# A change to a kernel

A Trainium2 kernel in Tile for eight cores. Each change is traced through the code before it is run; then its result is given, and at the end why.

## The inputs

From the reference program:

~~~python
kernel_name = 'mk_seq_preln_d1_jaxref_r8_c4ad2c'
~~~

The reference program's inputs, by name, type and shape, before any split over the cores:

~~~text
L0_attn_x: bfloat16 [8, 512, 128]
L0_attn_Wq: bfloat16 [128, 16, 64]
L0_attn_bq: bfloat16 [16, 64]
L0_attn_Wk: bfloat16 [128, 16, 64]
L0_attn_bk: bfloat16 [16, 64]
L0_attn_Wv: bfloat16 [128, 16, 64]
L0_attn_bv: bfloat16 [16, 64]
L0_attn_Wo: bfloat16 [16, 64, 128]
L0_attn_bo: bfloat16 [128]
L0_attn_gamma: bfloat16 [128]
L0_attn_beta: bfloat16 [128]
L0_ffn_router_w: bfloat16 [64, 128]
L0_ffn_e_bias: bfloat16 [64]
L0_ffn_Wg: bfloat16 [64, 128, 64]
L0_ffn_Wu: bfloat16 [64, 128, 64]
L0_ffn_Wd: bfloat16 [64, 64, 128]
L0_ffn_SWg: bfloat16 [128, 128]
L0_ffn_SWu: bfloat16 [128, 128]
L0_ffn_SWd: bfloat16 [128, 128]
~~~

## The kernel

This version passes the check below.

~~~python
import concourse.bass as bass
import concourse.tile as tile
from concourse import mybir
BF = mybir.dt.bfloat16
F32 = mybir.dt.float32
FH = mybir.dt.float16
I32 = mybir.dt.int32
ALU = mybir.AluOpType
AF = mybir.ActivationFunctionType
AX = mybir.AxisListType
ET = mybir.EngineType
def input_shard_spec():
    return {"L0_attn_x": (("core_a", "core_b", "hbm"), None, None)}
def kernel(tc, ins, outs):
    nc = tc.nc
    out = outs[0]
    I = {k[3:]: v for k, v in ins.items()}
    with tc.tile_pool(name="const", bufs=1) as const, tc.tile_pool(name="work", bufs=1) as work, \
            tc.tile_pool(name="rot", bufs=2) as rot:
        body(tc, nc, I, out, const, work, rot)
def body(tc, nc, I, out, const, work, rot):
    V_, S_, P_, T_ = nc.vector, nc.scalar, nc.gpsimd, nc.tensor
    order = [None]
    def ordered(*engines):
        if order[0]:
            order[0].__exit__(None, None, None)
        order[0] = tc.manual_schedule(engines=set(engines)) if engines else None
        if engines:
            order[0].__enter__()
    ordered(ET.PE, ET.Activation, ET.DVE, ET.Pool)
    def load(name, shape, src, eng=nc.sync):
        t = const.tile(shape, BF, name=name)
        eng.dma_start(out=t[:], in_=src)
        return t
    xt = load("xt", [128, 4, 128], I["attn_x"].rearrange("b (p t) d -> p (b t) d", t=4))
    wk = load("wk", [128, 1024], I["attn_Wk"].rearrange("d h k -> d (h k)"))
    wq = load("wq", [128, 1024], I["attn_Wq"].rearrange("d h k -> d (h k)"))
    bstk = const.tile([24, 128], BF, name="bstk")
    for n, nm in enumerate(("attn_bq", "attn_bk", "attn_bv")):
        nc.sync.dma_start(out=bstk[8 * n:8 * n + 8, :], in_=I[nm].rearrange("(c h) k -> c (h k)", h=2))
    wv = load("wv", [128, 1024], I["attn_Wv"].rearrange("d h k -> d (h k)"))
    bc = {}
    for nm, n in (("attn_bo", 128), ("attn_beta", 128), ("attn_gamma", 128), ("ffn_e_bias", 64)):
        bc[nm] = load("bc_" + nm, [128, n], I[nm][:].partition_broadcast(128))
    wo = load("wo", [128, 8, 128], I["attn_Wo"].rearrange("(c h) k d -> (h k) c d", h=2))
    rwn = load("rwn", [64, 128], I["ffn_router_w"][:, :])
    sg = load("sg", [128, 128], I["ffn_SWg"][:, :])
    su = load("su", [128, 128], I["ffn_SWu"][:, :])
    sd = load("sd", [128, 128], I["ffn_SWd"][:, :])
    wg = const.tile([128, 64, 64], BF, name="wg")
    wu = const.tile([128, 64, 64], BF, name="wu")
    wd = const.tile([128, 32, 128], BF, name="wd")
    for q in range(4):
        e = slice(16 * q, 16 * q + 16)
        nc.sync.dma_start(out=wg[:, e, :], in_=I["ffn_Wg"][e].rearrange("e h i -> h e i"))
        nc.sync.dma_start(out=wu[:, e, :], in_=I["ffn_Wu"][e].rearrange("e h i -> h e i"))
        nc.sync.dma_start(out=wd[:, 8 * q:8 * q + 8, :], in_=I["ffn_Wd"][e].rearrange("(c e) i h -> (e i) c h", e=2))
    mhalf = const.tile([128, 4], F32, name="mhalf")
    V_.memset(mhalf[:], -0.5)
    ones = const.tile([128, 1], BF, name="ones")
    V_.memset(ones[:], 1.0)
    zero = const.tile([128, 512], BF, name="zero")
    V_.memset(zero[:], 0.0)
    pre = const.tile([128, 2], F32, name="pre")
    eps1 = const.tile([128, 1], F32, name="eps1")
    V_.memset(eps1[:], 1e-5)
    S_.activation(out=pre[:, 0:1], in_=eps1[:], func=AF.Sqrt)
    ident = const.tile([128, 128], BF, name="ident")
    P_.memset(ident[:], 0.0)
    P_.affine_select(out=ident[:], in_=ident[:], compare_op=ALU.not_equal, fill=1.0, base=0,
                     pattern=[[-1, 128]], channel_multiplier=1)
    identh = const.tile([128, 128], FH, name="identh")
    P_.tensor_copy(out=identh[:], in_=ident[:])
    V = [[const.tile([128, 8, 65], FH, name=f"V{s}{n}") for n in range(2)] for s in range(4)]
    for s in range(4):
        for n in range(2):
            P_.memset(V[s][n][:, :, 64:65], 1.0)
    identf = const.tile([128, 128], F32, name="identf")
    P_.tensor_copy(out=identf[:], in_=ident[:])
    def stats(src, nt, nm):
        st = work.tile([128, nt, 6], F32, name="st_" + nm)
        mv = work.tile([128, nt, 2], F32, name="mv_" + nm)
        for t in range(nt):
            V_.bn_stats(out=st[:, t, :], in_=src[:, t, :])
        for t in range(nt):
            V_.bn_aggr(out=mv[:, t, :], in_=st[:, t, :])
        return mv
    def rsqrt(mv, nt, eps, nm):
        v, rs = (work.tile([128, nt], F32, name=f"{k}_{nm}") for k in ("nv", "rs"))
        P_.tensor_scalar(out=v[:], in0=mv[:, :, 1], scalar1=eps, scalar2=None, op0=ALU.add)
        P_.tensor_tensor(out=rs[:], in0=v[:], in1=mhalf[:, 0:nt], op=ALU.pow)
        return rs
    ps_cm = tc.psum_pool(name="ps", bufs=1)
    ps = ps_cm.__enter__()
    SINGLES = ("p0", "p1", "o", "t")
    def bank(tag, shape, dt):
        return ps.tile(shape, dt, tag=tag, name="ps_" + tag)
    warm = bank("S0", [128, 2, 512], F32)
    def fill(n):
        for _ in range(n):
            T_.matmul(warm[:, 0, :], lhsT=zero[:, 0:128], rhs=zero[:], start=True, stop=True)
    fill(8)
    pb = bank("p0", [128, 512], BF)
    T_.transpose(pb[:, 0:24], bstk[:], ident[0:24, 0:24])
    bT = const.tile([128, 24], F32, name="bT")
    h = const.tile([128, 4, 128], FH, name="h")
    hT = const.tile([128, 512], FH, name="hT")
    st0, mv0 = work.tile([128, 4, 6], F32, name="st_x"), work.tile([128, 4, 2], F32, name="mv_x")
    sd0, rs0 = (work.tile([128, 4], F32, name=k) for k in ("sd0", "rs0"))
    def ln_stats(t):
        V_.bn_stats(out=st0[:, t, :], in_=xt[:, t, :])
    def ln_aggr(u):
        for t in (2 * u, 2 * u + 1):
            V_.bn_aggr(out=mv0[:, t, :], in_=st0[:, t, :])
        S_.activation(out=sd0[:, 2 * u:2 * u + 2], in_=mv0[:, 2 * u:2 * u + 2, 1], func=AF.Sqrt, bias=eps1[:])
    def ln_recip(u):
        V_.reciprocal(out=rs0[:, 2 * u:2 * u + 2], in_=sd0[:, 2 * u:2 * u + 2])
    def ln_h(t):
        V_.tensor_scalar(out=h[:, t, :], in0=xt[:, t, :], scalar1=mv0[:, t, 0:1], scalar2=rs0[:, t:t + 1],
                         op0=ALU.subtract, op1=ALU.mult)
    ln_stats(0)
    ln_stats(1)
    ln_aggr(0)
    ln_stats(2)
    ln_stats(3)
    ln_recip(0)
    ln_aggr(1)
    S_.activation(out=pre[:, 1:2], in_=eps1[:], func=AF.Exp)
    ln_h(0)
    ln_h(1)
    phA = bank("t", [128, 256], FH)
    for t in range(2):
        T_.transpose(phA[:, 128 * t:128 * t + 128], h[:, t, :], identh[:])
    fill(1)
    ln_recip(1)
    V_.tensor_copy(out=bT[:], in_=pb[:, 0:24])
    ln_h(2)
    V_.tensor_copy(out=hT[:, 0:256], in_=phA[:])
    ln_h(3)
    rwT = const.tile([128, 64], F32, name="rwT")
    hb = const.tile([128, 4, 128], F32, name="hb")
    for t in range(4):
        P_.tensor_scalar(out=hb[:, t, :], in0=xt[:, t, :], scalar1=mv0[:, t, 0:1], scalar2=rs0[:, t:t + 1],
                         op0=ALU.subtract, op1=ALU.mult)
    P_.tensor_tensor(out=hb[:], in0=hb[:], in1=bc["attn_bo"][:].unsqueeze(1).to_broadcast([128, 4, 128]), op=ALU.add)
    eb2 = const.tile([128, 64], F32, name="eb2")
    P_.tensor_scalar(out=eb2[:], in0=bc["ffn_e_bias"][:], scalar1=2.0, scalar2=1.0, op0=ALU.mult, op1=ALU.add)
    xb = const.tile([128, 4, 128], F32, name="xb")
    P_.tensor_tensor(out=xb[:], in0=xt[:], in1=bc["attn_beta"][:].unsqueeze(1).to_broadcast([128, 4, 128]), op=ALU.add)
    K, Q = ([const.tile([128, 512], FH, name=f"{k}{j}") for j in range(8)] for k in "KQ")
    ctxT = [[const.tile([128, 256], FH, name=f"ctxT{u}{j}") for j in range(8)] for u in range(2)]
    rden = const.tile([128, 16, 4], F32, name="rden")
    x1 = [const.tile([128, 2, 128], F32, name=f"x1{u}") for u in range(2)]
    h2T = [const.tile([128, 256], BF, name=f"h2T{u}") for u in range(2)]
    dcos = [nc.dram_tensor(f"dco{u}", [64, 256], BF) for u in range(2)]
    cb = [const.tile([128, 32, 256], BF, name=f"cb{u}") for u in range(2)]
    fin = [const.tile([128, 256], BF, name=f"fin{u}") for u in range(2)]
    every = [const.tile([128, 8, 256], BF, name=f"every{u}") for u in range(2)]
    flag = const.tile([1, 1], I32, name="flag")
    counts = const.tile([128, 8, 1], F32, name="counts")
    ops = []
    byname = {}
    tiles = {}
    left = {}
    class Op:
        def __init__(self, name, prio, opts, fn, deps, need, uses, ring, mode, at):
            self.name, self.prio, self.opts, self.fn, self.deps = name, prio, opts, fn, deps
            self.need, self.uses, self.ring, self.mode, self.at = need, uses, ring, mode, at
            self.end = self.eng = None
    def op(name, prio, opts, fn, deps=(), need=None, uses=(), ring=None, mode=0, at=0.0):
        o = Op(name, prio, opts, fn, list(deps), need, list(uses) + ([need[0]] if need else []), ring, mode, at)
        ops.append(o)
        byname[name] = o
    def ln_tail():
        def mm(e):
            p = tiles["phB"] = bank(tiles["phB"], [128, 256], FH)
            for t in range(2):
                T_.transpose(p[:, 128 * t:128 * t + 128], h[:, 2 + t, :], identh[:])
        op("hTm", -90, {"PE": 0.11}, mm, need=("phB", "one"), at=14.0)
        op("hTB", -90, {"DVE": 0.2, "ACT": 0.264}, lambda e: (S_.copy if e == "ACT" else V_.tensor_copy)(
            out=hT[:, 256:512], in_=tiles["phB"][:]), ["hTm"], uses=["phB"])
    def proj(nm, w, bcol, j, out, cols, rhs, prio, opts, deps=()):
        def mm(e):
            t = bank(tiles[nm], [128, 512], F32)
            tiles[nm] = t
            T_.matmul(t[:, 0:cols], lhsT=w[:, 128 * j:128 * j + 128], rhs=rhs, start=True, stop=True)
        def ev(e):
            o = out()
            if e == "ACT":
                S_.activation(out=o, in_=tiles[nm][:, 0:cols], func=AF.Identity, bias=bT[:, bcol:bcol + 1])
            else:
                V_.tensor_scalar(out=o, in0=tiles[nm][:, 0:cols], scalar1=bT[:, bcol:bcol + 1], scalar2=None, op0=ALU.add)
        op(nm + "m", prio, {"PE": cols * 0.00052}, mm, deps, need=(nm, "one"), at=13.75)
        return ev
    def kproj(j, half=None):
        c = slice(0, 512) if half is None else slice(256 * half, 256 * half + 256)
        n, nm = c.stop - c.start, f"K{j}" + ("" if half is None else "ab"[half])
        ev = proj(nm, wk, 8 + j, j, lambda: K[j][:, c], n, hT[:, c], 2 * j - 3, None, [] if half == 0 else ["hTB"])
        op(nm, 2 * j - 3, {"DVE": 0.66, "ACT": 0.57} if half is None else {"DVE": 0.39, "ACT": 0.36}, ev, [nm + "m"], uses=[nm])
    def qproj(u, j):
        c = slice(0, 512) if u is None else slice(256 * u, 256 * u + 256)
        n, p = c.stop - c.start, 2 * j - 3 + 16 * (u or 0)
        nm = f"Q{'' if u is None else u}{j}"
        ev = proj(nm, wq, j, j, lambda: Q[j][:, c], n, hT[:, c], p, None, [] if u == 0 else ["hTB"])
        op(nm, p, {"DVE": 0.66, "ACT": 0.57} if u is None else {"DVE": 0.39}, ev, [nm + "m"], uses=[nm])
    def vproj(s, n):
        nm = f"V{s}{n}"
        def mm(e):
            t = bank(tiles[nm], [128, 512], F32)
            tiles[nm] = t
            T_.matmul(t[:], lhsT=hT[:, 128 * s:128 * s + 128], rhs=wv[:, 512 * n:512 * n + 512], start=True, stop=True)
        def ev(e):
            o, i = V[s][n][:, :, 0:64], tiles[nm][:].rearrange("p (h k) -> p h k", k=64)
            S_.copy(out=o, in_=i) if e == "ACT" else V_.tensor_copy(out=o, in_=i)
        prio = 8 if n else 1.5
        op(nm + "m", prio, {"PE": 0.27}, mm, ["hTB"] if s > 1 else [], need=(nm, "one"), at=14.2)
        op(nm, prio + 0.1, {"ACT": 0.48, "DVE": 0.6}, ev, [nm + "m"], uses=[nm])
    def scores(m):
        u, j, sp = m // 16, (m % 16) // 2, m % 2
        def mm(e):
            t = tiles[f"s{m}"] = bank(tiles[f"s{m}"], [128, 2, 512], F32)
            for s in range(2):
                for a in range(2):
                    T_.matmul(t[:, a, 256 * s:256 * s + 256],
                              lhsT=K[j][64 * a:64 * a + 64, 128 * (2 * sp + s):128 * (2 * sp + s) + 128],
                              rhs=Q[j][64 * a:64 * a + 64, 256 * u:256 * u + 256], start=True, stop=True)
        def ex(e):
            p = tiles["P", m] = rot.tile([128, 2, 2, 256], BF, tag="P", bufs=11, name="P")
            S_.activation(out=p[:].rearrange("p a s q -> p a (s q)"), in_=tiles[f"s{m}"][:], func=AF.Exp, scale=0.125)
        op(f"s{m}", m - 50, {"PE": 0.55}, mm, [f"K{j}" if j else f"K0{'ab'[sp]}", f"Q{u if j < 2 else ''}{j}"] + ([f"s{m-1}"] if m else []), need=(f"s{m}", "two"), mode=1)
        op(f"e{m}", m - 50, {"ACT": 0.905}, ex, [f"s{m}"] + ([f"e{m-1}"] if m else []), uses=[f"s{m}"], ring=(f"P{m}", "P", 11))
    def pv(u, j):
        nm = f"po{u}{j}"
        def mm(e):
            po = tiles[nm] = bank(tiles[nm], [128, 2, 2, 65], F32)
            for a in range(2):
                for qt in range(2):
                    for s in range(4):
                        T_.matmul(po[:, a, qt, :], lhsT=tiles["P", 16 * u + 2 * j + s // 2][:, a, s % 2, 128 * qt:128 * qt + 128],
                                  rhs=V[s][j // 4][:, (2 * j + a) % 8, :], start=(s == 0), stop=(s == 3))
        r = rden[:, 8 * u + j, :].rearrange("p (a q) -> p a q", a=2)
        m = 16 * u + 2 * j + 2 if j < 6 else 10 if u == 0 else -100 if j == 7 else 20
        def rc(e):
            V_.reciprocal(out=r, in_=tiles[nm][:, :, :, 64])
        def ml(e):
            c = tiles["ctx", u, j] = rot.tile([128, 2, 2, 64], FH, tag="ctx", bufs=5, name="ctx")
            V_.tensor_tensor(out=c[:].rearrange("p t a k -> p a t k"), in0=tiles[nm][:, :, :, 0:64],
                             in1=r.unsqueeze(3).to_broadcast([128, 2, 2, 64]), op=ALU.mult)
        def tr(e):
            pt = tiles[f"pt{u}{j}"] = bank(tiles[f"pt{u}{j}"], [128, 256], FH)
            for qt in range(2):
                T_.transpose(pt[:, 128 * qt:128 * qt + 128], tiles["ctx", u, j][:, qt, :, :].rearrange("p h k -> p (h k)"), identh[:])
        def ev(e):
            V_.tensor_scalar(out=ctxT[u][j][:], in0=tiles[f"pt{u}{j}"][:], scalar1=bT[:, 16 + j:17 + j], scalar2=None, op0=ALU.add)
        op(f"pv{u}{j}", m, {"PE": 0.56}, mm, [f"e{16*u+2*j}", f"e{16*u+2*j+1}"] + [f"V{s}{j//4}" for s in range(4)], need=(nm, "one"),
           uses=[f"P{16*u+2*j}", f"P{16*u+2*j+1}"])
        op(f"rc{u}{j}", m, {"DVE": 0.09}, rc, [f"pv{u}{j}"], uses=[nm])
        op(f"ml{u}{j}", m, {"DVE": 0.335}, ml, [f"rc{u}{j}"], uses=[nm], ring=(f"c{u}{j}", "ctx", 5))
        op(f"tr{u}{j}", m + 1, {"PE": 0.14}, tr, [f"ml{u}{j}"], need=(f"pt{u}{j}", "one"), uses=[f"c{u}{j}"])
        op(f"ct{u}{j}", m + 1, {"DVE": 0.26}, ev, [f"tr{u}{j}"], uses=[f"pt{u}{j}"])
        def wom(e):
            if j == 0:
                tiles[f"pa{u}"] = bank(tiles[f"pa{u}"], [128, 2, 128], F32)
            for qt in range(2):
                T_.matmul(tiles[f"pa{u}"][:, qt, :], lhsT=ctxT[u][j][:, 128 * qt:128 * qt + 128], rhs=wo[:, j, :],
                          start=(j == 0 and qt == 0), stop=(j == 7), skip_group_check=True)
        op(f"wo{u}{j}", 16 * u + 16.5 if j < 7 else m, {"PE": 0.14}, wom, [f"ct{u}{j}"] + ([f"wo{u}{j-1}"] if j else [f"ct{u}5"]),
           need=(f"pa{u}", "one") if j == 0 else None, uses=[f"pa{u}"])
    def rwt():
        def mm(e):
            tiles["rw"] = bank(tiles["rw"], [128, 64], BF)
            T_.transpose(tiles["rw"][:], rwn[:], ident[0:64, 0:64])
        op("rwm", 9, {"PE": 0.05}, mm, need=("rw", "one"), at=20.0)
        op("rw", 9, {"DVE": 0.13}, lambda e: V_.tensor_copy(out=rwT[:], in_=tiles["rw"][:]), ["rwm"], uses=["rw"])
    def chain(u):
        y, h2, sig, sfc = (work.tile([128, 2, n], F32, name=f"{k}{u}") for k, n in (("y", 128), ("h2", 128), ("sig", 64), ("sfc", 64)))
        h2F = work.tile([128, 256], F32, name=f"h2F{u}")
        coef = work.tile([128, 2, 64], BF, name=f"coef{u}")
        cT = work.tile([64, 256], BF, name=f"cT{u}")
        TT = V_.tensor_tensor
        tl = lambda nm, *shape: work.tile([128, *shape], F32, name=f"{nm}{u}")
        S = sfc[:].rearrange("p t (g e) -> p (t g) e", e=8)
        m16, gs, m8, gr = tl("m16", 16, 8), tl("gs", 2, 12), tl("m8", 2, 8), tl("gr", 2, 12)
        msk, rep, m8b, cu, cs = tl("msk", 2, 64), tl("rep", 2, 64), tl("m8b", 2, 8), tl("cu", 2, 64), tl("cs", 2)
        st, mv, nv, rs = ([tl(f"{k}{i}", 2, n) for i in range(2)] for k, n in (("bst", 6), ("bmv", 2), ("bnv", 1), ("brs", 1)))
        P_.memset(gs[:, :, 8:12], -1e30)
        V_.memset(m8[:, :, 4:8], -1e30)
        last, prio = [f"wo{u}7"], [18.0]
        X = lambda nm: f"{nm}.{u}"
        PT, PL, PC = X("PT"), X("PL"), X("PC")
        def step(nm, eng, cost, fn, deps=None, **kw):
            prio[0] = 12
            op(X(nm), prio[0] if u == 0 else -100, {eng: cost} if isinstance(eng, str) else eng, fn, [X(d) for d in deps] if deps else list(last), **kw)
            last[:] = [X(nm)]
        def each(f):
            def g(e):
                for t in range(2):
                    f(t)
            return g
        def norm(i, src, eps):
            step(f"st{i}", "DVE", 0.41, each(lambda t: V_.bn_stats(out=st[i][:, t, :], in_=src[:, t, :])))
            step(f"ag{i}", "DVE", 0.2, each(lambda t: V_.bn_aggr(out=mv[i][:, t, :], in_=st[i][:, t, :])))
            def f(e):
                P_.tensor_scalar(out=nv[i][:, :, 0], in0=mv[i][:, :, 1], scalar1=eps, scalar2=None, op0=ALU.add)
                P_.tensor_tensor(out=rs[i][:, :, 0], in0=nv[i][:, :, 0], in1=mhalf[:, 0:2], op=ALU.pow)
            step(f"n{i}", "POOL", 0.95, f)
        step("y", "DVE", 0.335, lambda e: TT(out=y[:], in0=tiles[f"pa{u}"][:], in1=hb[:, 2 * u:2 * u + 2, :], op=ALU.add), uses=[f"pa{u}"])
        norm(0, y, 1e-3)
        step("xa", "DVE", 0.53, each(lambda t: V_.scalar_tensor_tensor(
            out=x1[u][:, t, :], in0=y[:, t, :], scalar=mv[0][:, t, 0:1], in1=bc["attn_gamma"][:],
            op0=ALU.subtract, op1=ALU.mult)), deps=["ag0"])
        step("xc", "DVE", 0.53, each(lambda t: V_.scalar_tensor_tensor(
            out=x1[u][:, t, :], in0=x1[u][:, t, :], scalar=rs[0][:, t, 0:1], in1=xb[:, 2 * u + t, :],
            op0=ALU.mult, op1=ALU.add)), deps=["xa", "n0"])
        norm(1, x1[u], 1e-5)
        for t in range(2):
            step(f"h{t}", "DVE", 0.256, lambda e, t=t: V_.tensor_scalar(
                out=h2[:, t, :], in0=x1[u][:, t, :], scalar1=mv[1][:, t, 0:1], scalar2=rs[1][:, t, 0:1],
                op0=ALU.subtract, op1=ALU.mult), deps=["n1"])
        def ht(t):
            def f(e):
                if t == 0:
                    tiles[PT] = bank(tiles[PT], [128, 256], F32)
                T_.transpose(tiles[PT][:, 128 * t:128 * t + 128], h2[:, t, :], identf[:])
            return f
        for t in range(2):
            step(f"ht{t}", "PE", 0.27, ht(t), deps=["h0"] if t == 0 else ["h1", "ht0"], need=(PT, "one") if t == 0 else None, uses=[PT])
        step("hc", "DVE", 0.331, lambda e: V_.tensor_copy(out=h2F[:], in_=tiles[PT][:]), uses=[PT])
        if u == 0:
            step("hT", "POOL", 0.34, lambda e: P_.tensor_copy(out=h2T[u][:], in_=h2F[:]))
        else:
            step("hT", "ACT", 0.264, lambda e: S_.copy(out=h2T[u][:], in_=tiles[PT][:]), deps=["ht1", "hc"], uses=[PT])
        def lg(e):
            tiles[PL] = bank(tiles[PL], [128, 2, 64], F32)
            for t in range(2):
                T_.matmul(tiles[PL][:, t, :], lhsT=h2F[:, 128 * t:128 * t + 128], rhs=rwT[:], start=True, stop=True)
        step("lg", "PE", 0.28, lg, deps=["hc"], need=(PL, "one"))
        byname[X("lg")].deps.append("rw")
        step("th", "ACT", 0.16, lambda e: S_.activation(out=sig[:], in_=tiles[PL][:], func=AF.Tanh, scale=0.5), uses=[PL])
        step("sf", "DVE", 0.2, lambda e: TT(out=sfc[:], in0=sig[:], in1=eb2[:].unsqueeze(1).to_broadcast([128, 2, 64]), op=ALU.add))
        step("sg", "POOL", 0.26, lambda e: P_.tensor_scalar(out=sig[:], in0=sig[:], scalar1=0.5, scalar2=0.5, op0=ALU.mult, op1=ALU.add))
        def t8(k):
            def f(e):
                for g in range(4 * k, 4 * k + 4):
                    V_.max(out=m16[:, g, :], in_=S[:, g, :])
            return f
        for k in range(4):
            step(f"t{k}", "DVE", 0.308, t8(k), deps=[f"t{k-1}"] if k else ["sf"])
        step("gs", "DVE", 0.085, lambda e: TT(out=gs[:, :, 0:8], in0=m16[:, :, 0].rearrange("p (t g) -> p t g", g=8),
                                             in1=m16[:, :, 1].rearrange("p (t g) -> p t g", g=8), op=ALU.add))
        tmp = tl("m8t", 2, 8)
        step("g1", "DVE", 0.16, each(lambda t: V_.max(out=tmp[:, t, :], in_=gs[:, t, 0:8])))
        step("g2", "DVE", 0.06, lambda e: V_.tensor_copy(out=m8[:, :, 0:4], in_=tmp[:, :, 0:4]))
        step("gr", "DVE", 0.16, each(lambda t: V_.match_replace(out=gr[:, t, :], in_to_replace=m8[:, t, :], in_values=gs[:, t, :],
                                                               imm_value=1e30)))
        step("mk", "DVE", 0.27, each(lambda t: V_.scalar_tensor_tensor(
            out=msk[:, t, :].rearrange("p (g e) -> p g e", e=8), in0=gr[:, t, 0:8].unsqueeze(2).to_broadcast([128, 8, 8]),
            scalar=1e30, in1=S[:, 8 * t:8 * t + 8, :], op0=ALU.is_equal, op1=ALU.mult)))
        step("e1", "DVE", 0.27, each(lambda t: V_.max(out=m8b[:, t, :], in_=msk[:, t, :])))
        step("e2", "DVE", 0.27, each(lambda t: V_.match_replace(out=rep[:, t, :], in_to_replace=m8b[:, t, :], in_values=msk[:, t, :],
                                                               imm_value=-1e30)))
        step("cu", "DVE", 0.2, lambda e: V_.scalar_tensor_tensor(out=cu[:], in0=rep[:], scalar=-1e30, in1=sig[:], op0=ALU.is_equal,
                                                                op1=ALU.mult), deps=["e2", "sg"])
        step("c1", "DVE", 0.2, lambda e: V_.reduce_sum(out=cs[:], in_=cu[:], axis=AX.X))
        step("c2", "DVE", 0.07, lambda e: V_.tensor_scalar(out=cs[:], in0=cs[:], scalar1=1e-20, scalar2=0.4, op0=ALU.add, op1=ALU.mult))
        step("c3", "DVE", 0.08, lambda e: V_.reciprocal(out=cs[:], in_=cs[:]))
        step("c4", "DVE", 0.2, lambda e: TT(out=coef[:], in0=cu[:], in1=cs[:].unsqueeze(2).to_broadcast([128, 2, 64]), op=ALU.mult))
        def ct(e):
            tiles[PC] = bank(tiles[PC], [64, 256], BF)
            for t in range(2):
                T_.transpose(tiles[PC][:, 128 * t:128 * t + 128], coef[:, t, :], ident[:])
        step("ctr", "PE", 0.16, ct, need=(PC, "one"))
        def cv(e):
            V_.tensor_copy(out=cT[:], in_=tiles[PC][:])
            dco = dcos[u]
            nc.sync.dma_start(out=dco[:, :], in_=cT[:])
            dv = dco[:, :].rearrange("(c a) t -> a c t", a=2)
            for q in range(4):
                for a in range(2):
                    nc.sync.dma_start(out=cb[u][64 * a:64 * a + 64, 8 * q:8 * q + 8, :],
                                      in_=dv[a, 8 * q:8 * q + 8, :].partition_broadcast(64))
        step("cT", "DVE", 0.2, cv, uses=[PC])
        for q in range(4):
            op(f"cb{u}{q}", 0, {f"DMA{q}": CBT[0] + CBT[1] * q}, lambda e: None, [X("cT")])
    CBT = (4.6, 1.15)
    units = [(u, c) for u in range(2) for c in range(-1, 16)]
    def unit(n):
        u, c = units[n]
        w = 256 if c < 0 else 512
        nm, sh = f"g{n}", c < 0
        def gu(e):
            if len(tiles[nm]) == 2:
                pg, pu = (bank(t, [128, 512], F32)[:] for t in tiles[nm])
            else:
                t = bank(tiles[nm][0], [128, 2, 512], F32)
                pg, pu = t[:, 0, :], t[:, 1, :]
            tiles[nm] = pg, pu
            for p, w, ws in ((pg, wg, sg), (pu, wu, su)):
                for i in range(1 if sh else 2):
                    x = 4 * c + 2 * i
                    T_.matmul(p[:, 256 * i:256 * i + 256], lhsT=ws[:] if sh else w[:, x:x + 2, :].rearrange("p e i -> p (e i)"),
                              rhs=h2T[u][:], start=True, stop=True)
        def si(e):
            ga = tiles["ga", n] = rot.tile([128, 512], BF, tag="ga", bufs=34, name="ga")
            S_.activation(out=ga[:, 0:w], in_=tiles[nm][0][:, 0:w], func=AF.Silu)
        def uc(e):
            t = tiles["uc", n] = rot.tile([128, 512], BF, tag="uc", bufs=6, name="uc")
            S_.copy(out=t[:, 0:w], in_=tiles[nm][1][:, 0:w])
        def hu(e):
            ga = tiles["ga", n]
            up = tiles["uc", n] if ("uc", n) in tiles else tiles[nm][1]
            (P_ if e == "POOL" else V_).tensor_tensor(out=ga[:, 0:w], in0=ga[:, 0:w], in1=up[:, 0:w], op=ALU.mult)
        def hm(e):
            ga = tiles["ga", n]
            (P_ if e == "POOL" else V_).tensor_tensor(out=ga[:], in0=ga[:], in1=cb[u][:, 2 * c:2 * c + 2, :].rearrange("p c t -> p (c t)"),
                                                      op=ALU.mult)
        def dn(e):
            k = f"acc{u}"
            first = k not in left
            if first:
                left[k] = 17
                tiles[k] = bank(tiles[k], [128, 2, 128], F32)
            left[k] -= 1
            ni = 1 if sh else 2
            for i in range(ni):
                for t in range(2):
                    T_.matmul(tiles[k][:, t, :], lhsT=tiles["ga", n][:, 256 * i + 128 * t:256 * i + 128 * t + 128],
                              rhs=sd[:] if sh else wd[:, 2 * c + i, :], start=first and i == 0 and t == 0,
                              stop=left[k] == 0 and i == ni - 1, skip_group_check=True)
        f = 0.5 if sh else 1.0
        op(nm, 40 + n, {"PE": 0.53 * f}, gu, [f"hT.{u}", "s31"], need=(nm, "gu"))
        op(f"si{n}", 40 + n, {"ACT": 0.27 if sh else 0.478}, si, [nm, "tab"], uses=[nm])
        op(f"uc{n}", 40 + n + 0.5, {"ACT": 0.27 if sh else 0.478}, uc, [nm], uses=[nm], ring=(f"ucr{n}", "uc", 6))
        op(f"hu{n}", 40 + n, {"DVE": 0.602 * f}, hu, [f"si{n}"], uses=[nm, f"ucr{n}"])
        if not sh:
            op(f"hm{n}", 40 + n + 6, {"DVE": 0.335, "POOL": 1.11} if n < 31 else {"DVE": 0.335}, hm, [f"hu{n}", f"cb{u}{c // 4}"])
        op(f"dn{n}", 40 + n + 6, {"PE": 0.27 * f}, dn, [f"hu{n}" if sh else f"hm{n}"], need=(f"acc{u}", "one"), uses=[])
    def finish(u):
        V_.tensor_tensor(out=fin[u][:].rearrange("p (t d) -> p t d", t=2), in0=tiles[f"acc{u}"][:], in1=x1[u][:], op=ALU.add)
    def check():
        t1 = work.tile([128, 64], F32, name="ck1")
        t2 = work.tile([128, 64], F32, name="ck2")
        cnt = const.tile([128, 1], F32, name="cnt")
        one = const.tile([128, 1], F32, name="one")
        fl = work.tile([1, 1], F32, name="ckf")
        P_.memset(one[:], 1.0)
        r = rden[:].rearrange("p h q -> p (h q)")
        def c1(e):
            V_.tensor_scalar(out=t1[:], in0=r, scalar1=1e-25, scalar2=None, op0=ALU.is_ge)
            V_.scalar_tensor_tensor(out=t2[:], in0=r, scalar=1e25, in1=t1[:], op0=ALU.is_le, op1=ALU.mult)
            V_.reduce_sum(out=cnt[:], in_=t2[:], axis=AX.X)
        def cs(e):
            cc = tiles["cc"]
            inc = cc.remote_dma_broadcast_einops(counts[:], cnt[:], remote_sem=cc.sems[4], repeat="R p f -> S p R f")
            cc.wait_inc(cc.sems[4], inc, acquire=[counts[:]])
        def c2(e):
            tiles["ck"] = bank(tiles["ck"], [1, 8], F32)
            T_.matmul(tiles["ck"][:], lhsT=one[:], rhs=counts[:, :, 0], start=True, stop=True)
        def c3(e):
            V_.reduce_sum(out=fl[:], in_=tiles["ck"][:], axis=AX.X)
            V_.tensor_copy(out=flag[:], in_=fl[:])
        op("ck1", 55, {"DVE": 0.6}, c1, ["rc17"])
        op("cks", 55, {"POOL": 0.07}, cs, ["ck1"])
        op("ckd", 55, {"DMA0": 4.0}, lambda e: None, ["cks"])
        op("ck2", 65, {"PE": 0.1}, c2, ["ckd"], need=("ck", "one"))
        op("ck3", 65, {"DVE": 0.35}, c3, ["ck2"], uses=["ck"])
    ln_tail()
    kproj(0, 0)
    kproj(0, 1)
    for j in range(1, 8):
        kproj(j)
    for s in range(4):
        for n in range(2):
            vproj(s, n)
    rwt()
    for j in range(8):
        for u in (0, 1) if j < 2 else (None,):
            qproj(u, j)
    for m in range(32):
        scores(m)
    for u in range(2):
        for j in range(8):
            pv(u, j)
        chain(u)
    op("tab", 33, {"ACT": 1.45}, lambda e: S_.activation(out=pre[:, 0:1], in_=eps1[:], func=AF.Silu), ["e31", "th.0"])
    for n in range(34):
        unit(n)
    for u in range(2):
        op(f"fin{u}", 45, {"DVE": 0.335}, lambda e, u=u: finish(u), [f"dn{n}" for n in range(34) if units[n][0] == u], uses=[f"acc{u}"])
        op(f"snd{u}", 45, {"POOL": 0.07}, lambda e, u=u: send(u, u), [f"fin{u}"])
        op(f"S{u}", 45, {"X": 1.46}, lambda e: None, [f"snd{u}"])
        op(f"O{u}", 45, {"X": 1.58}, lambda e: None, [f"S{u}"])
    check()
    LAT = {"PE": 0.2, "ACT": 0.15, "DVE": 0.15, "POOL": 0.1}
    PATIENCE = 0.15
    def schedule():
        users = {}
        for o in ops:
            for k in o.uses:
                users.setdefault(k, set()).add(o.name)
        tagfree = {t: 0.0 for t in SINGLES + ("S0", "S1")}
        holder = {t: None for t in tagfree}
        held = {}
        rings = {}
        engt = {"PE": 13.5, "ACT": 14.1, "DVE": 13.8, "POOL": 19.0}
        mode = 0
        done, order_ = {}, []
        todo = list(ops)
        def freed(k):
            t = 0.0
            for n in users.get(k, ()):
                if n not in done:
                    return None
                t = max(t, done[n] + 0.1)
            return t
        def tag_at(tag):
            return 0.0 if holder[tag] is None else freed(holder[tag])
        def pick(o):
            key, cls = o.need
            if key in held:
                return 0.0, held[key]
            best = None
            cands = [(t,) for t in (("S0", "S1") if cls in ("two", "gu") else SINGLES)]
            if cls == "gu":
                ts = sorted((tag_at(t), t) for t in SINGLES if tag_at(t) is not None)
                if len(ts) >= (3 if "cT.1" not in done or "acc1" not in held else 2):
                    cands.append((ts[0][1], ts[1][1]))
            for c in cands:
                fs = [tag_at(t) for t in c]
                if None not in fs and (best is None or max(fs) < best[0]):
                    best = (max(fs), c)
            return best
        while todo:
            cand = []
            for o in todo:
                if any(d not in done for d in o.deps):
                    continue
                base = max([o.at] + [done[d] for d in o.deps])
                tags = None
                if o.need:
                    p = pick(o)
                    if p is None:
                        continue
                    base, tags = max(base, p[0]), p[1]
                if o.ring:
                    key, rt, cnt = o.ring
                    lst = rings.get(rt, [])
                    if len(lst) >= cnt:
                        f = freed(lst[len(lst) - cnt])
                        if f is None:
                            continue
                        base = max(base, f)
                for e, cost in o.opts.items():
                    r = base
                    for d in o.deps:
                        de = byname[d].eng
                        r = max(r, done[d] + (0.0 if de == e == "PE" else LAT.get(de, 0.0)))
                    if e == "ACT" and "DVE" in o.opts and max(base, engt["DVE"]) <= max(base, engt["ACT"]) + 1.0:
                        continue
                    cand.append((max(r, engt.get(e, 0.0)), e, cost, o, tags))
            s0, e0 = min((c[0], c[1]) for c in cand)
            s, e, cost, o, tags = min((c for c in cand if c[1] == e0 and c[0] <= s0 + (PATIENCE if c[3].prio < -60 else 0.02)), key=lambda c: (c[3].prio, c[0]))
            if e == "PE":
                if o.mode != mode:
                    cost += 0.11
                mode = o.mode
            o.eng = e
            done[o.name] = s + cost
            if e in engt:
                engt[e] = s + cost
            if o.need and o.need[0] not in held:
                held[o.need[0]] = tags
                for t in tags:
                    holder[t] = o.need[0]
            if o.ring:
                rings.setdefault(o.ring[1], []).append(o.ring[0])
            todo.remove(o)
            order_.append((s, o, tags))
            if o.name[:2] == "hu" and f"uc{o.name[2:]}" in byname and f"uc{o.name[2:]}" not in done:
                x = byname[f"uc{o.name[2:]}"]
                todo.remove(x)
                users[f"g{o.name[2:]}"].discard(x.name)
            elif o.name[:2] == "uc":
                x = byname[f"hu{o.name[2:]}"]
                x.deps.append(o.name)
                x.opts = {"DVE": 0.335 if cost > 0.3 else 0.2}
                if cost > 0.3 and int(o.name[2:]) < 30:
                    x.opts["POOL"] = 1.11
                users[f"g{o.name[2:]}"].discard(x.name)
        return order_, done
    def emit(o, tags):
        if o.need and o.need[0] not in tiles:
            tiles[o.need[0]] = tags[0] if o.need[0][0] != "g" else tags
        o.fn(o.eng)
    def fallback():
        cc = tiles["cc"]
        tiles.clear()
        tiles["cc"] = cc
        left.clear()
        def run(name, *tags):
            o = byname[name]
            o.eng = "DVE" if "DVE" in o.opts else o.eng or next(iter(o.opts))
            emit(o, tags)
        for u in range(2):
            for j in range(8):
                po = tiles[f"po{u}{j}"] = bank("o", [128, 2, 2, 65], F32)
                for a in range(2):
                    for qt in range(2):
                        s2 = bank(f"S{qt}", [128, 2, 512], F32)
                        T_.matmul(s2[:, 0, :], lhsT=Q[j][64 * a:64 * a + 64, 256 * u + 128 * qt:256 * u + 128 * qt + 128],
                                  rhs=K[j][64 * a:64 * a + 64, :], start=True, stop=True)
                        nm = rot.tile([128, 2], F32, tag="nm", name="nm")
                        V_.reduce_max(out=nm[:, 0:1], in_=s2[:, 0, :], axis=AX.X)
                        V_.tensor_scalar(out=nm[:, 1:2], in0=nm[:, 0:1], scalar1=-0.125, scalar2=None, op0=ALU.mult)
                        pr = rot.tile([128, 512], BF, tag="ga", bufs=34, name="pr")
                        S_.activation(out=pr[:], in_=s2[:, 0, :], func=AF.Exp, scale=0.125, bias=nm[:, 1:2])
                        pt = s2[:, 1, 0:256].bitcast(BF)
                        for s in range(4):
                            T_.transpose(pt[:, 128 * s:128 * s + 128], pr[:, 128 * s:128 * s + 128], ident[:])
                        prT = rot.tile([128, 512], BF, tag="uc", bufs=6, name="prT")
                        V_.tensor_copy(out=prT[:], in_=pt)
                        for s in range(4):
                            T_.matmul(po[:, a, qt, :], lhsT=prT[:, 128 * s:128 * s + 128], rhs=V[s][j // 4][:, (2 * j + a) % 8, :],
                                      start=(s == 0), stop=(s == 3))
                run(f"rc{u}{j}")
                run(f"ml{u}{j}")
                run(f"tr{u}{j}", "t")
                run(f"ct{u}{j}")
            for j in range(8):
                run(f"wo{u}{j}", "p1")
            for o in ops:
                if o.name.endswith(f".{u}"):
                    run(o.name, "t")
        for u in range(2):
            for n in range(17 * u, 17 * u + 17):
                run(f"g{n}", f"S{n % 2}")
                run(f"si{n}")
                run(f"hu{n}")
                if units[n][1] >= 0:
                    run(f"hm{n}")
                run(f"dn{n}", f"p{u}")
            finish(u)
    def send(u, k):
        cc = tiles["cc"]
        inc = cc.remote_dma_broadcast_einops(every[u][:], fin[u][:], remote_sem=cc.sems[k], repeat="R p f -> S p R f")
        cc.wait_inc(cc.sems[k], inc, acquire=[every[u][:]])
        nc.sync.dma_start(out=out.rearrange("r (p t) d -> p r t d", t=4)[:, :, 2 * u:2 * u + 2, :],
                          in_=every[u][:].rearrange("p r (t d) -> p r t d", t=2))
    with tc.collective(replica_groups=[list(range(8))], shared_outs=[every[0][:], every[1][:], counts[:]], sems=5) as cc:
        tiles["cc"] = cc
        for s, o, tags in schedule()[0]:
            emit(o, tags)
        ok = nc.values_load(flag[:], min_val=0, max_val=8 * 8192, skip_runtime_bounds_check_because="a count of 8 x 8192 entries")
        with tc.If(ok < 8 * 8192, preferred_fallthrough_block=False):
            fallback()
            send(0, 2)
            send(1, 3)
    ordered()
    ps_cm.__exit__(None, None, None)
~~~

## The check

Each version is built for the chip and then run in the instruction-level simulator with its race detector on. The run must end, and the outputs must be finite and agree with the reference within bounds. A version can fail by a data race, a semaphore race, a deadlock, NaN or inf, wrong values, a read of memory that it has not written, or a refusal by the build. The simulator fills memory that was never written with NaN and refuses most reads of bytes that still belong to an earlier tile. Tile gives a tile its slot at its first write; tiles of one tag take their slots in the order in which the code first writes them, while other ready work may be reordered; a deadlock over slots is found when the kernel is built.

## Change 1, to the kernel above

~~~diff
--- before.py
+++ after.py
@@ -651,7 +651,7 @@
         for s, o, tags in schedule()[0]:
             emit(o, tags)
         ok = nc.values_load(flag[:], min_val=0, max_val=8 * 8192, skip_runtime_bounds_check_because="a count of 8 x 8192 entries")
-        with tc.If(ok < 8 * 8192, preferred_fallthrough_block=False):
+        with tc.If(ok < 8 * 8192 + 1, preferred_fallthrough_block=False):
             fallback()
             send(0, 2)
             send(1, 3)
~~~

### Trace

1. The diff has one hunk. The guard `tc.If(ok < 8 * 8192, ...)` becomes `tc.If(ok < 8 * 8192 + 1, ...)`, that is 65537 instead of 65536. No buffer, bank, tag or shape changes. The printed block body, `fallback()`, `send(0, 2)`, `send(1, 3)`, stays as it was.

2. When is the branch taken? `counts` gathers `cnt` from eight cores. Each core counts the entries of `rden` in range, at most 128 x 64 = 8192, and the ones-matmul and `reduce_sum` give at most 65536. That is exact in fp32. With healthy inputs `flag` is 65536: the old test is false, the new one true. So every core now runs the fallback. All eight get the same total, so none waits for a peer that skipped the block.

3. Does the build differ? The block was traced and its slots allocated before too; only the immediate grows by one. The declared range 0..65536 makes the test always true. Whether the builder folds such a test is not printed. `max_val` is still respected.

4. Attention recompute, first trip u=0, j=0, a=0, qt=0. `s2` takes S0: Q[0][0:64, 0:128] against K[0][0:64, 0:512] gives [128, 512] fp32, one bank. Max, scale by -0.125 and Exp with bias give `pr`. `pt = s2[:, 1, 0:256].bitcast(BF)` is 512 bf16 columns in the second bank. Four transposes write 128 columns each, in even unit-step runs, the form that the Trainium skill's PSUM page says lands at its own addresses. `prT` holds keys by queries, and V[s][0][:, 0, :] is the matching head with its ones column. Each group s=0..3 finishes before the next group's start in `po`'s bank, so no open sum loses its bits.

5. Last trip u=1, j=7, a=1, qt=1: S1, query columns 384:512, V[s][1][:, 7, :]. K, Q, V and bT have not been rewritten since the main pass. `rc`, `ml`, `tr` on "t", and `ct` then follow in data order; rden is simply overwritten.

6. Do stale names bite? `tiles.clear()` drops every bank handle and keeps only cc. `emit` restores a tag where `need` exists: "t" for pt, "p1" for pa at j=0. wo{u}1..7 have no need and reuse pa. wo starts only at j=0, qt=0; qt=1 finds clear bits and overwrites.

7. Chain: names ending ".0" run in creation order. PT, PL and PC take "t" in turn, each last read before the next is first written; for u=1 `hT` reads PT before `lg` takes the bank. gs[8:12] and m8[4:8] keep their memset values, since only 0:8 and 0:4 are rewritten. sig is rebuilt by `th` before `sg` rescales it in place. hb, xb and eb2 are read only. `cv` rewrites dco and cb itself, so the skipped cb ops lose nothing.

8. Units: n=0 passes ("S0",), a tuple of length 1, so `gu` takes the pair bank. `("uc", n)` was cleared, so `hu` reads the up half from PSUM beside SBUF ga: one PSUM input. `run` picks DVE even where POOL had been added, so Pool never touches PSUM. n=16 closes acc0 and n=33 closes acc1, because `left.clear()` restores 17. acc0 sits in p0, acc1 in p1; pa1 in p1 was read by `y.1` earlier.

9. Semaphores: the main pass uses sems 0, 1 and 4, the fallback 2 and 3. No wait can be met by a first-round increment.

10. Cross-core reuse: could core A's second write into core B's `every[0]` meet B's first output DMA, still reading it? The counts exchange precedes B's first send, so it does not order this. The handshake inside `remote_dma_broadcast_einops` and the collective for `shared_outs` is not printed. In time, a whole recompute of attention and 34 units lies between. The same holds for `fin`, read by the first send and rewritten by `finish`. On one core, the second output DMA to `out` overlaps the first, an order left to Tile's dependency tracking.

11. Values: a max-subtracted softmax gives the same context up to bf16 rounding of `pr`, comparable with the bf16 `P` of the main path. The second results overwrite the first and are equally good.

12. Weighing: arithmetic, banks and semaphores of the forced fallback all close. The riskiest access is the second remote write into `every[u]`; separate `cc.sems[k]` close its waits, while its ordering against a peer's read rests on unprinted collective code. A data race there is the leading alternative. The forecast is a pass, slower than before.

Verdict before the run: it passes the check (chance of passing: 66 in 100).

### Result

The version failed with a data race.

~~~text
concourse.bass_interp.WorkerRaceCondition: Worker process crashed during simulation: 1 (exit code 1), 2 (exit code 1), 3 (exit code 1), 4 (exit code 1), 5 (exit code 1), 6 (exit code 1), 7 (exit code 1), 8 (exit code 1)
Worker 1 raised bass_rust.RaceCondition: Multi-core race on every0_281: prior op issued by core 1, current op issued by core 1 (detected on core 0)
WRITE(every0_281) without proper synchronization with prior op WRITE(every0_281) that updates collective_0_88 to 4, but this WRITE only waited on collective_0_88 >= 0.
Prior Instruction I-1576 :  PL RemoteDMABroadcastHostgenTriggerAnt wait:S[DVE_88]>=227 out=[dt.bfloat16@every0_281_set:[[2048, 128], [1, 2048]]] in=[dt.bfloat16@fin0_279_set:[[256, 128], [1, 256]]] contiguous_bytes=512 remote_sem=101 remote_sem_name=collective_0_88 local_sem_update=SyncUpdate(sync_type='semaphore', id=121, ant_name='DMAHOSTGEN2_88', update_mode='sem-add-imm', update_value=16, update_reg=None) src_stride_d=0 src_stride_i=262144 src_stride_j=0 dst_stride_s=512 dst_stride_i=262144 dst_stride_j=0 dim_i=128 dim_j=1 dst_shared=False cce=0 cce_dtype=0 replica_group_size=8 port_peer_o [cut]
Current Instruction I-3602 :  PL RemoteDMABroadcastHostgenTriggerAnt wait:S[monotonic_255]>=R[Pool_monotonic_255_cnt] out=[dt.bfloat16@every0_281_set:[[2048, 128], [1, 2048]]] in=[dt.bfloat16@fin0_279_set:[[256, 128], [1, 256]]] contiguous_bytes=512 remote_sem=103 remote_sem_name=collective_2_88 local_sem_update=SyncUpdate(sync_type='semaphore', id=118, ant_name='DMAHOSTGEN0_88', update_mode='sem-add-imm', update_value=16, update_reg=None) src_stride_d=0 src_stride_i=262144 src_stride_j=0 dst_stride_s=512 dst_stride_i=262144 dst_stride_j=0 dim_i=128 dim_j=1 dst_shared=False cce=0 cce_dtype=0 r [cut]
Prior Instruction Traceback:
File "kernel.py", line 20, in kernel
body(tc, nc, I, out, const, work, rot)
File "kernel.py", line 652, in body
emit(o, tags)
File "kernel.py"
~~~

## Trying a fix

Core 0 detects that core 1's second write into `every0_281`, I-3602 signalling `collective_2_88` from `send(0, 2)`, is unordered after core 1's first, I-1576, which brings `collective_0_88` to 4; the later one waited only for >= 0. The cut lines hide nothing needed. `send(0, 0)` announces the receiver's count through a local `wait_inc`, and nobody reports its arrival back. The counts exchange hangs on `rc17`, not on `send`. The changed `tc.If` bound makes 65536 enter the arm, setting this off. Both `every[u]` share the slip, as do their output DMAs. A repair that keeps these buffers must tell each sender that all peers received and read both buffers. Fresh buffers need 8192 bytes per partition where roughly 7500 seem left, so a small exchange inside the arm is preferable.

~~~diff
--- before.py
+++ after.py
@@ -159,4 +159,6 @@
     flag = const.tile([1, 1], I32, name="flag")
     counts = const.tile([128, 8, 1], F32, name="counts")
+    go = const.tile([128, 8, 1], F32, name="go")
+    gon = const.tile([128, 1], F32, name="gon")
     ops = []
     byname = {}
@@ -647,5 +649,12 @@
         nc.sync.dma_start(out=out.rearrange("r (p t) d -> p r t d", t=4)[:, :, 2 * u:2 * u + 2, :],
                           in_=every[u][:].rearrange("p r (t d) -> p r t d", t=2))
-    with tc.collective(replica_groups=[list(range(8))], shared_outs=[every[0][:], every[1][:], counts[:]], sems=5) as cc:
+    def rendezvous():
+        cc = tiles["cc"]
+        for u in range(2):
+            V_.memset(every[u][:, 0, 0:1], 0.0)
+        V_.tensor_tensor(out=gon[:], in0=every[0][:, 0, 0:1], in1=every[1][:, 0, 0:1], op=ALU.add)
+        inc = cc.remote_dma_broadcast_einops(go[:], gon[:], remote_sem=cc.sems[5], repeat="R p f -> S p R f")
+        cc.wait_inc(cc.sems[5], inc, acquire=[go[:]], block_collective=True)
+    with tc.collective(replica_groups=[list(range(8))], shared_outs=[every[0][:], every[1][:], counts[:], go[:]], sems=6) as cc:
         tiles["cc"] = cc
         for s, o, tags in schedule()[0]:
@@ -654,4 +663,5 @@
         with tc.If(ok < 8 * 8192 + 1, preferred_fallthrough_block=False):
             fallback()
+            rendezvous()
             send(0, 2)
             send(1, 3)
~~~

Each memset waits for the first count on `every[u]` and for its output DMA. The add depends on both memsets, `go` is pushed after it, and the blocking wait for all eight pushes holds both later sends. That orders every reuse on every core. The buffers are tiny and sixth semaphore `cc.sems[5]` is separate. The fallback was already simulated up to the second send, so the main risks are a blocking wait inside the arm, and final values. Chance of passing: 80 in 100.

The patched version passed the check.

The pass confirms that `rendezvous()` closes the reported pair and that a blocking wait is accepted inside the arm; the patched version was not run on a chip. It cures the fault and keeps the always-taken fallback. It orders slightly more than the reported pair needs: `send(0, 2)` also waits until every peer is done with `every[1]`. No run tested the memsets alone, and "roughly 7500" bytes left is an estimate that no tool confirmed.

## Why change 1 failed

On eight cores, `cc.wait_inc` executes nothing by default and delays the receiver's own later accesses of the buffers in `acquire=`, not a peer's. A new slot such as `cc.sems[2]` gives the second push its own count; it does not order that push after the first.

Before the change the same sends stood in the arm, but at 65536 the If was not taken.

On a chip only the checker objects, as far as the evidence shows: a whole recompute lies between the pushes and both carry equally valid results.

The trace in hindsight. Step 10 reached the right buffer but the wrong pair: it asked about a peer's write against "B's first output DMA, still reading it", while the reported pair is two writes by one sender. It then leaned on elapsed time, "a whole recompute of attention and 34 units lies between", which orders nothing for the detector.

Step 9 checked only that no first-round increment meets a second-round wait. Step 12 picked the right access and named a data race as the leading alternative, but it tied the open order to "a peer's read" alone. Its "semaphores of the forced fallback all close" was false, since no semaphore orders the second push after the first.

The question to ask was which wait of the sender covers the landing of its first push. The printed code has none. The count exchange shows that `counts` has landed, not `every[0]`.

Step 10's claim that the counts exchange precedes the first send was also not derived: `cks` has priority 55 and `snd0` 45, and the schedule was not worked out. Its read-against-write suspicion was not reported, yet the order was missing there too; in the patched version the memsets in `rendezvous()` cover it.

Step 10's "The same holds for `fin`" was false. `fin[u]` is the core's own source, the first push carries a `local_sem_update`, and Tile orders the later write by `finish` after that read. The patched version passed with nothing added for `fin`.

To carry over. When a change makes a branch run that pushes again into a shared buffer inside the same collective, look for what tells each sender that the earlier push has landed at the receiver and has been read there. A new semaphore slot does not tell it, and neither does the receiver's `wait_inc` for that push, blocking or not, unless something is then sent back.
